# A change to a kernel

A Trainium2 kernel in Tile for eight cores. Each change is traced through the code before it is run; then its result is given, and at the end why.

## The inputs

From the reference program:

~~~python
kernel_name = 'mk_prb_d1_jaxref_r4_de97dd'
_drawn_inputs = setup_float32
def setup_float32(seed: int=0):
    np.random.seed(seed)
    _w = jnp.asarray
    def _L0_attn_setup():
        import jax, jax.numpy as jnp
        import numpy as np
        D_IN = 256
        D_OUT = 256
        key = jax.random.key(0)
        kx, kq, kk, kv = jax.random.split(key, 4)
        B, S = (4, 512)
        scale = 1.0 / np.sqrt(D_IN)
        return {'x': jax.random.normal(kx, (B, S, D_IN), dtype=jnp.float32), 'Wq': jax.random.normal(kq, (D_IN, D_OUT), dtype=jnp.float32) * scale, 'Wk': jax.random.normal(kk, (D_IN, D_OUT), dtype=jnp.float32) * scale, 'Wv': jax.random.normal(kv, (D_IN, D_OUT), dtype=jnp.float32) * scale}
    _L0_attn_in = _L0_attn_setup()
    def _L0_ffn_setup():
        import jax, jax.numpy as jnp
        import numpy as np
        DMODEL = 256
        N_EXPERTS = 16
        EXPERT_SIZE = 64
        K = 4
        key = jax.random.key(0)
        k1, k2, k3, k4 = jax.random.split(key, 4)
        std_sel = 1.0 / np.sqrt(DMODEL)
        std_val = 1.0 / np.sqrt(N_EXPERTS * EXPERT_SIZE)
        return {'x': jax.random.normal(k1, (4, 512, DMODEL), dtype=jnp.float32), 'expert_sel': jax.random.normal(k2, (N_EXPERTS, DMODEL), dtype=jnp.float32) * std_sel, 'keys': jax.random.normal(k3, (N_EXPERTS, DMODEL, EXPERT_SIZE), dtype=jnp.float32) * std_sel, 'values': jax.random.normal(k4, (N_EXPERTS, EXPERT_SIZE, DMODEL), dtype=jnp.float32) * std_val, 'route_scale': jnp.ones((1,), dtype=jnp.float32)}
    _L0_ffn_in = _L0_ffn_setup()
    _d = {'L0_attn_x': _L0_attn_in['x'], 'L0_attn_Wq': _L0_attn_in['Wq'], 'L0_attn_Wk': _L0_attn_in['Wk'], 'L0_attn_Wv': _L0_attn_in['Wv'], 'L0_ffn_expert_sel': _L0_ffn_in['expert_sel'], 'L0_ffn_keys': _L0_ffn_in['keys'], 'L0_ffn_values': _L0_ffn_in['values'], 'L0_ffn_route_scale': _L0_ffn_in['route_scale']}
    _x0 = _d['L0_attn_x']
    _d['L0_attn_x'] = jax.random.normal(jax.random.fold_in(jax.random.key(0), 1), (16, 1024, 256), dtype=_x0.dtype)
    del _x0
    return _d
def setup_float32(seed=0):
    import zlib
    import numpy as np
    out = dict(_drawn_inputs(seed))
    spreads = {}
    factors = {}
    for name, (base, spread) in spreads.items():
        noise = np.random.default_rng([zlib.crc32(name.encode()), seed]).standard_normal(out[name].shape)
        drawn = base * np.exp(spread * noise) if base else spread * noise
        out[name] = jnp.asarray(drawn.astype(out[name].dtype))
    for name, factor in factors.items():
        out[name] = (out[name] * factor).astype(out[name].dtype)
    return out
def setup_inputs():
    return {k: jnp.asarray(v).astype(jnp.bfloat16) for k, v in setup_float32(0).items()}
~~~

## The kernel

This version passes the check below.

~~~python
import concourse.bass as bass
import concourse.tile as tile
from concourse import mybir
from concourse.libnrt import (
    PhysicalAddress,
    get_dma_mask_from_physical,
    logical_to_physical_core_id,
)
from concourse.masks import make_identity
BF = mybir.dt.bfloat16
F32 = mybir.dt.float32
I32 = mybir.dt.int32
ACT = mybir.ActivationFunctionType
OP = mybir.AluOpType
AX = mybir.AxisListType
ET = mybir.EngineType
P = 128
D = 256
S = 1024
NB = 2
NT = 16
NE = 16
EPS = 1e-5
SCALE = 1.0 / 16.0
SIGMA8_LIMIT = 4.2**8
CHUNKS = tuple((a, 2) for a in range(0, 6, 2)) + tuple((a, 1) for a in range(6, 16))
def input_shard_spec():
    return {"L0_attn_x": (("core_a", "core_b", "hbm"), None, None)}
def kernel(tc, ins, outs):
    nc = tc.nc
    x_in = ins["L0_attn_x"]
    out = outs[0]
    with (
        tc.sbuf_pool(name="recv", bufs=1) as rp,
        tc.sbuf_pool(name="const", bufs=1) as cp,
        tc.sbuf_pool(name="main", bufs=1) as mp,
        tc.sbuf_pool(name="work", bufs=2) as wp,
        tc.tile_pool(name="dram", bufs=1, space=bass.MemoryType.DRAM) as dp,
        tc.psum_pool(name="ps", bufs=1) as pp,
    ):
        recv = [
            rp.tile([P, 8, nt, D], BF, name=f"recv{c}")
            for c, (_, nt) in enumerate(CHUNKS)
        ]
        with tc.collective(
            replica_groups=[list(range(8))],
            shared_outs=[r[:] for r in recv],
            sems=len(CHUNKS),
        ) as cc:
            with tc.manual_schedule(engines={ET.PE, ET.Activation, ET.DVE, ET.Pool}):
                body(tc, nc, ins, x_in, out, cp, mp, wp, dp, pp, recv, cc)
def body(tc, nc, ins, x_in, out, cp, mp, wp, dp, pp, recv, cc):
    def bank(tag, bufs, shape=(P, 512), dtype=F32, name=None):
        return pp.tile(list(shape), dtype, tag=tag, bufs=bufs, name=name or f"ps_{tag}")
    wq = cp.tile([P, 2, D], BF, name="wq")
    wk = cp.tile([P, 2, D], BF, name="wk")
    wv = cp.tile([P, 2, D], BF, name="wv")
    xs = mp.tile([P, NT, D], BF, name="xs")
    ksb = cp.tile([P, 2, NE, 64], BF, name="ksb")
    vsb = cp.tile([P, 8, D], BF, name="vsb")
    sel = cp.tile([NE, D], BF, name="sel")
    rsc = cp.tile([P, 1], BF, name="rsc")
    xr = x_in.rearrange("b (t p) d -> p (b t) d", p=P)
    warm = cp.tile([P, 512], BF, name="warm")
    ones = cp.tile([P, 1], F32, name="ones")
    half = cp.tile([P, 4], F32, name="half")
    dume = cp.tile([P, 1], F32, name="dume")
    nc.vector.memset(ones[:], 1.0)
    nc.scalar.activation(dume[:], ones[:], ACT.Exp)
    nc.vector.memset(warm[:], 0.0)
    nc.vector.memset(half[:], -0.5)
    nc.sync.dma_start(out=xs[:, 0:2, :], in_=xr[:, 0:2, :])
    nc.scalar.dma_start(out=wq[:], in_=ins["L0_attn_Wq"].rearrange("(k p) e -> p k e", p=P))
    nc.sync.dma_start(out=xs[:, 2:4, :], in_=xr[:, 2:4, :])
    nc.scalar.dma_start(out=wk[:], in_=ins["L0_attn_Wk"].rearrange("(k p) e -> p k e", p=P))
    nc.sync.dma_start(out=xs[:, 4:8, :], in_=xr[:, 4:8, :])
    nc.sync.dma_start(out=sel[:], in_=ins["L0_ffn_expert_sel"][:, :])
    nc.sync.dma_start(out=wv[:], in_=ins["L0_attn_Wv"].rearrange("(k p) e -> p k e", p=P))
    keys = ins["L0_ffn_keys"]
    for k in range(2):
        nc.sync.dma_start(
            out=ksb[:, k, :, :],
            in_=keys[:, k * P : (k + 1) * P, :].rearrange("e p h -> p e h"),
        )
    nc.sync.dma_start(out=xs[:, 8:12, :], in_=xr[:, 8:12, :])
    nc.sync.dma_start(out=xs[:, 12:16, :], in_=xr[:, 12:16, :])
    nc.sync.dma_start(out=rsc[:], in_=ins["L0_ffn_route_scale"][:].partition_broadcast(P))
    nc.sync.dma_start(
        out=vsb[:],
        in_=ins["L0_ffn_values"].rearrange("e h d -> (e h) d").rearrange("(k p) d -> p k d", p=P),
    )
    ident = cp.tile([P, P], BF, name="ident")
    make_identity(nc, ident[:])
    tri = cp.tile([P, P], BF, name="tri")
    nc.gpsimd.memset(tri[:], 1.0)
    nc.gpsimd.affine_select(
        out=tri[:], in_=tri[:], compare_op=OP.is_ge, fill=0.0, base=0, pattern=[[1, P]], channel_multiplier=-1
    )
    negm = cp.tile([P, P], F32, name="negm")
    nc.gpsimd.memset(negm[:], 0.0)
    nc.gpsimd.affine_select(
        out=negm[:], in_=negm[:], compare_op=OP.is_ge, fill=-3.0e38, base=0,
        pattern=[[-1, P]], channel_multiplier=1,
    )
    vaug = mp.tile([P, NT, 258], BF, name="vaug")
    nc.gpsimd.memset(vaug[:, :, 256:257], 1.0)
    def spin(n):
        pw = bank("o", 1, name="pw")
        for _ in range(n):
            nc.tensor.matmul(pw[:], warm[:, 0:P], warm[:], start=True, stop=True)
    xnT = mp.tile([P, 2, NT * P], BF, name="xnT")
    xk1 = mp.tile([P, NT * P], BF, name="xk1")
    zT = mp.tile([P, 2, NT * P], BF, name="zT")
    mv = mp.tile([P, NT, 2], F32, name="mv")
    st6 = mp.tile([P, NT, 6], F32, name="st6")
    rstd = mp.tile([P, NT], F32, name="rstd")
    nmr = mp.tile([P, NT], F32, name="nmr")
    ac = cp.tile([P, 2, D], BF, name="ac")
    selT = cp.tile([P, 2, NE], BF, name="selT")
    xns, pts, es, gts, lgs = {}, {}, {}, {}, {}
    gsb = mp.tile([P, 8, NT * P], BF, name="gsb")
    def stats(g, lo=0, hi=4):
        for t in range(4 * g + lo, 4 * g + hi):
            nc.vector.bn_stats(st6[:, t, :], xs[:, t, :])
        for t in range(4 * g + lo, 4 * g + hi):
            nc.vector.bn_aggr(mv[:, t, :], st6[:, t, :])
    def scale(g):
        sl = slice(4 * g, 4 * g + 4)
        ve = wp.tile([P, 4], F32, name="ve", tag="ve")
        nc.vector.tensor_scalar(ve[:], mv[:, sl, 1], EPS, None, OP.add)
        nc.gpsimd.tensor_tensor(rstd[:, sl], ve[:], half[:], OP.pow)
    def norm(g):
        sl = slice(4 * g, 4 * g + 4)
        nc.vector.scalar_tensor_tensor(nmr[:, sl], mv[:, sl, 0], -1.0, rstd[:, sl], OP.mult, OP.mult)
        xn = wp.tile([P, 4, D], BF, name="xn", tag="xn")
        xns[g] = xn
        for i in range(4):
            t = 4 * g + i
            sc, bi = rstd[:, t : t + 1], nmr[:, t : t + 1]
            if i < 2:
                nc.vector.tensor_scalar(xn[:, i, :], xs[:, t, :], sc, bi, OP.mult, OP.add)
            elif i == 2 and g == 0:
                nc.scalar.activation(xn[:, i, :], xs[:, t, :], ACT.Identity, scale=sc, bias=bi)
            else:
                nc.gpsimd.tensor_scalar(xn[:, i, :], xs[:, t, :], sc, bi, OP.mult, OP.add)
    def trans(g):
        xn = xns.pop(g)
        pt = bank("h", 3, (P, 2, 512), BF, name="ptx")
        pts[g] = pt
        for i in range(4):
            for k in range(2):
                nc.tensor.transpose(pt[:, k, i * P : (i + 1) * P], xn[:, i, k * P : (k + 1) * P], ident[:])
    def trans_out(g):
        pt = pts.pop(g)
        q = slice(g * 512, g * 512 + 512)
        nc.scalar.copy(xnT[:, 0, q], pt[:, 0, :])
        nc.vector.tensor_copy(xnT[:, 1, q], pt[:, 1, :])
        nc.gpsimd.tensor_copy(xk1[:, q], xnT[:, 1, q])
        nc.gpsimd.memset(xk1[0:1, q], 1.0)
    def evac(eng, dst, src):
        if eng == "v":
            nc.vector.tensor_copy(dst, src)
        else:
            nc.scalar.copy(dst, src)
    def zproj(g, m, eng=None):
        q = slice(g * 512, g * 512 + 512)
        pz = bank("s", 3, name="pz")
        for k in range(2):
            nc.tensor.matmul(pz[:], ac[:, k, m * P : (m + 1) * P], xnT[:, k, q], start=k == 0, stop=k == 1)
        evac(eng, zT[:, m, q], pz[:])
    def vproj(g, j, eng=None):
        if j == 0:
            lgs[g] = bank("f", 1, (P, 4, NE), name="lgp")
            if g % 2 == 0:
                es[g // 2] = wp.tile([P, 8, NE], F32, name="sige", tag="sige")
        lgp = lgs[g]
        pv = bank("s", 3, (P, 2, D), name="pv")
        for i in range(2):
            t = 4 * g + 2 * j + i
            for k in range(2):
                xT = xnT[:, k, t * P : (t + 1) * P]
                nc.tensor.matmul(lgp[:, 2 * j + i, :], xT, selT[:, k, :], start=k == 0, stop=k == 1)
                nc.tensor.matmul(pv[:, i, :], xT, wv[:, k, :], start=k == 0, stop=k == 1)
        t = 4 * g + 2 * j
        if j == 1:
            h = 4 * (g % 2)
            nc.scalar.activation(es[g // 2][:, h : h + 4, :], lgp[:], ACT.Exp, scale=-1.0)
        evac(eng, vaug[:, t : t + 2, 0:D], pv[:])
    gst = {}
    def gate_a(b):
        e = es.pop(b)
        prob = wp.tile([P, 8, NE], F32, name="prob", tag="prob")
        nc.vector.tensor_scalar(e[:], e[:], 1.0, None, OP.add)
        nc.vector.reciprocal(prob[:], e[:])
        gst[b] = [prob, wp.tile([P, 8, 8], F32, name="top", tag="top")]
    def gate_b(b):
        prob, top = gst[b]
        rest = wp.tile([P, 8, NE], F32, name="rest", tag="rest")
        for t in range(8):
            nc.vector.max(top[:, t, :], prob[:, t, :])
        ssum = wp.tile([P, 8], F32, name="ssum", tag="ssum")
        nc.vector.tensor_reduce(ssum[:], top[:, :, 0:4], AX.X, OP.add)
        nc.vector.memset(top[:, :, 4:8], -1.0)
        gst[b] += [rest, ssum]
    def gate_c(b):
        prob, top, rest, ssum = gst[b]
        nc.vector.tensor_scalar(ssum[:], ssum[:], 1e-9, None, OP.max)
        rs = wp.tile([P, 8], F32, name="rs", tag="rs")
        nc.vector.reciprocal(rs[:], ssum[:])
        for t in range(8):
            nc.vector.match_replace(rest[:, t, :], top[:, t, :], prob[:, t, :], 0.0)
        nc.vector.tensor_scalar(rs[:], rs[:], rsc[:], None, OP.mult)
        nc.vector.tensor_tensor(prob[:], prob[:], rest[:], OP.subtract)
        gt = wp.tile([P, NE, 8], BF, name="gt", tag="gt")
        gts[b] = gt
        nc.vector.tensor_tensor(
            gt[:].rearrange("p e t -> p t e"), prob[:], rs[:].unsqueeze(2).to_broadcast([P, 8, NE]), OP.mult
        )
    def gate_out(b):
        gt = gts.pop(b)
        pg = bank("f", 1, (P, P), BF, name="pg")
        nc.tensor.transpose(pg[:], gt[:].rearrange("p e t -> p (e t)"), ident[:])
        gT = wp.tile([P, P], BF, name="gT", tag="gT")
        nc.vector.tensor_copy(gT[:], pg[:])
        gd = dp.tile([P, P], BF, name=f"gd{b}")
        nc.sync.dma_start(out=gd[:], in_=gT[:])
        gv = gd[:].rearrange("(r o t) q -> o r (t q)", o=2, t=8)
        for h in range(2):
            for o in range(2):
                nc.sync.dma_start(
                    out=gsb[64 * o : 64 * o + 64, :, b * S + h * 512 : b * S + h * 512 + 512],
                    in_=gv[o, :, h * 512 : h * 512 + 512].partition_broadcast(64),
                )
    hrs = {}
    def ffn1(g, m, on_dve=False):
        ph = bank("h", 3, name="ph")
        for k in range(2):
            nc.tensor.matmul(
                ph[:], ksb[:, k, 2 * m : 2 * m + 2, :].rearrange("p e h -> p (e h)"),
                xnT[:, k, g * 512 : g * 512 + 512], start=k == 0, stop=k == 1,
            )
        hr = wp.tile([P, 512], BF, name="hr", tag=f"hr{g % 2}", bufs=8)
        hrs[g, m] = hr
        if on_dve:
            nc.vector.tensor_scalar(hr[:], ph[:], 0.0, None, OP.max)
        else:
            nc.scalar.activation(hr[:], ph[:], ACT.Relu)
    def gating(g, m):
        gh = gsb[:, m, g * 512 : g * 512 + 512]
        nc.vector.tensor_tensor(gh, hrs.pop((g, m))[:], gh, OP.mult)
    def fallback(b):
        with tc.If(okv == 0):
            mx = wp.tile([P, 8, 2], F32, name="mx", tag="mx", bufs=1)
            for i in range(8):
                q0 = b * S + i * P
                ncols = (i + 1) * P
                for c in range(2):
                    w = min(512, ncols - c * 512)
                    if w <= 0:
                        nc.vector.tensor_copy(mx[:, i, 1:2], mx[:, i, 0:1])
                        continue
                    ps = bank("s", 3, name="psm")
                    for k in range(2):
                        nc.tensor.matmul(
                            ps[:, 0:w], zT[:, k, q0 : q0 + P],
                            xnT[:, k, b * S + c * 512 : b * S + c * 512 + w], start=k == 0, stop=k == 1,
                        )
                    if c * 512 + w == ncols:
                        nc.vector.tensor_tensor(ps[:, w - P : w], ps[:, w - P : w], negm[:], OP.add)
                    nc.vector.tensor_reduce(mx[:, i, c : c + 1], ps[:, 0:w], AX.X, OP.max)
            mb = wp.tile([P, 8], F32, name="mb", tag="mb", bufs=1)
            nc.vector.tensor_tensor(mb[:], mx[:, :, 0], mx[:, :, 1], OP.max)
            mneg = wp.tile([P, 8], BF, name="mneg", tag="mneg", bufs=1)
            nc.vector.tensor_scalar(mneg[:], mb[:], -1.0, None, OP.mult)
            for h in range(2):
                pm = bank("f", 1, name="pm")
                for i in range(4):
                    nc.tensor.matmul(
                        pm[0:1, i * P : (i + 1) * P], mneg[:, 4 * h + i : 4 * h + i + 1], ident[:], start=True, stop=True
                    )
                nc.vector.tensor_copy(zT[0:1, 1, b * S + h * 512 : b * S + h * 512 + 512], pm[0:1, :])
    pps, xfs = {}, {}
    def scores(g, j):
        b, hf = divmod(g, 2)
        if g not in pps:
            pps[g] = wp.tile([P, 8, 512], BF, name="ptile", tag="ptile")
        pt = pps[g]
        lo = max(hf * 512, j * P)
        w = hf * 512 + 512 - lo
        ps = bank("s", 3, name="psc")
        q0 = b * S + lo
        k0 = b * S + j * P
        nc.tensor.matmul(ps[:, 0:w], xnT[:, 0, k0 : k0 + P], zT[:, 0, q0 : q0 + w], start=True, stop=False)
        nc.tensor.matmul(ps[:, 0:w], xk1[:, k0 : k0 + P], zT[:, 1, q0 : q0 + w], start=False, stop=True)
        off = lo - hf * 512
        nc.scalar.activation(pt[:, j, off : off + w], ps[:, 0:w], ACT.Exp, scale=SCALE)
        if j * P >= hf * 512:
            diag = pt[:, j, off : off + P]
            if g < 2:
                nc.gpsimd.affine_select(
                    out=diag, in_=diag, compare_op=OP.is_ge, fill=0.0, base=0, pattern=[[1, P]], channel_multiplier=-1
                )
            else:
                nc.vector.tensor_tensor(diag, diag, tri[:], OP.mult)
    def ffn2(g, i):
        t = 4 * g + i
        pf = bank("f", 1, (P, D), name="pff")
        for m in range(8):
            nc.tensor.matmul(pf[:], gsb[:, m, t * P : (t + 1) * P], vsb[:, m, :], start=m == 0, stop=m == 7)
        xf = wp.tile([P, D], F32, name="xf", tag="xf", bufs=3)
        nc.vector.tensor_tensor(xf[:], xs[:, t, :], pf[:], OP.add)
        xfs[t] = xf
    def pv_part(g, i):
        b, hf = divmod(g, 2)
        pt = pps[g]
        t = 4 * g + i
        n = 4 * hf + i + 1
        po = bank("o", 1, (P, 257), name="po")
        for j in range(n):
            nc.tensor.matmul(
                po[:], pt[:, j, i * P : (i + 1) * P], vaug[:, b * 8 + j, 0:257], start=j == 0, stop=j == n - 1
            )
        rl = wp.tile([P, 1], F32, name="rl", tag="rl")
        nc.vector.reciprocal(rl[:], po[:, 256:257])
        c = next(n for n, (a, k) in enumerate(CHUNKS) if a <= t < a + k)
        a, nt = CHUNKS[c]
        nc.vector.scalar_tensor_tensor(recv[c][:, 0, t - a, :], po[:, 0:D], rl[:], xfs.pop(t)[:], OP.mult, OP.add)
        if t == a + nt - 1:
            ship(c)
    outv = out.rearrange("(r b) s d -> b s r d", b=2)
    def ship(c):
        a, nt = CHUNKS[c]
        for arm in tc.SwitchCoreId([ET.Pool, ET.SP], n=128):
            rank = arm.logical % 8
            base = arm.logical - rank
            dst = PhysicalAddress.from_phys(
                logical_to_physical_core_id(base, arm.node_id_4), node_id=arm.node_id_4
            )
            if rank:
                cc.remote_dma(
                    recv[c][:, rank, :, :], recv[c][:, 0, :, :], remote_sem=cc.sems[c],
                    pid=dst.pnc, routing_id=dst.rid,
                    dma_engine_mask=get_dma_mask_from_physical(arm.pa.phys, dst.phys),
                )
            else:
                if c == 0:
                    cc.wait_entry_barrier(synchronizes=[recv[0][:]])
                inc = sum(
                    bin(
                        get_dma_mask_from_physical(
                            logical_to_physical_core_id(base + r, arm.node_id_4), dst.phys
                        )
                    ).count("1")
                    for r in range(1, 8)
                )
                cc.wait_inc(cc.sems[c], inc, acquire=[recv[c][:, 1:8, :, :]])
                for t in range(a, a + nt):
                    b, i = divmod(t, 8)
                    nc.sync.dma_start(
                        out=outv[b, i * P : (i + 1) * P, :, :], in_=recv[c][:, :, t - a, :]
                    )
    def interleave(*lists):
        n = max(len(x) for x in lists)
        done = [0] * len(lists)
        for s in range(n):
            for x, work in enumerate(lists):
                while done[x] * n < (s + 1) * len(work):
                    work[done[x]]()
                    done[x] += 1
    spin(5)
    wt = []
    for nm, w in (("q", wq), ("k", wk)):
        pt = bank("h", 3, (P, 2, D), BF, name=f"pt{nm}")
        for e in range(2):
            for k in range(2):
                nc.tensor.transpose(pt[:, e, k * P : (k + 1) * P], w[:, k, e * P : (e + 1) * P], ident[:])
        t = cp.tile([P, 2, D], BF, name=f"w{nm}T")
        nc.scalar.copy(t[:], pt[:])
        wt.append(t)
    wqT, wkT = wt
    stats(0)
    scale(0)
    stats(1, 0, 2)
    spin(2)
    pa = bank("s", 3, (P, 2, D), name="pa")
    for k in range(2):
        for e in range(2):
            nc.tensor.matmul(pa[:, k, :], wqT[:, e, k * P : (k + 1) * P], wkT[:, e, :], start=e == 0, stop=e == 1)
    acol = cp.tile([P, 2], F32, name="acol")
    nc.scalar.mul(acol[:], pa[:, :, 128], -1.0)
    for k in range(2):
        nc.scalar.activation(ac[:, k, :], pa[:, k, :], ACT.Identity, bias=acol[:, k : k + 1])
    norm(0)
    a_bf = cp.tile([P, 2, D], BF, name="a_bf")
    nc.vector.tensor_copy(a_bf[:], pa[:])
    pselT = bank("f", 1, (P, 2, NE), BF, name="pselT")
    for k in range(2):
        nc.tensor.transpose(pselT[:, k, :], sel[:, k * P : (k + 1) * P], ident[:NE, :NE])
    spin(2)
    trans(0)
    nc.vector.tensor_copy(selT[:], pselT[:])
    trans_out(0)
    stats(1, 2, 4)
    scale(1)
    gram = cp.tile([P, 2, D], BF, name="gram")
    junk = cp.tile([P, 2, D], BF, name="junk")
    ssq = cp.tile([P, 1], F32, name="ssq")
    okf = cp.tile([1, 1], I32, name="okf")
    def square(src):
        pb = bank("s", 3, (P, 2, D), name="pb")
        for m in range(2):
            for k in range(2):
                nc.tensor.matmul(pb[:, m, :], src[:, k, m * P : (m + 1) * P], src[:, k, :], start=k == 0, stop=k == 1)
        return pb
    def flag():
        pf = bank("o", 1, (P, 512), name="pf")
        nc.tensor.matmul(pf[0:1, 0:1], ssq[:], ones[:], start=True, stop=True)
        nc.vector.tensor_scalar(okf[:], pf[0:1, 0:1], SIGMA8_LIMIT, None, OP.is_le)
    pb = square(a_bf)
    zproj(0, 0)
    zproj(0, 1, "v")
    nc.vector.tensor_copy(gram[:], pb[:])
    norm(1)
    vproj(0, 0)
    vproj(0, 1, "v")
    pb = square(gram)
    trans(1)
    trans_out(1)
    nc.scalar.activation(junk[:], pb[:], ACT.Square, accum_out=ssq[:])
    ffn1(0, 0)
    ffn1(0, 1)
    stats(2)
    scale(2)
    zproj(1, 0)
    zproj(1, 1, "v")
    ffn1(0, 2, True)
    vproj(1, 0)
    vproj(1, 1)
    flag()
    norm(2)
    ffn1(0, 3)
    ffn1(0, 4)
    okv = nc.values_load(okf[:], engines=[ET.PE, ET.DVE], min_val=0, max_val=1)
    fallback(0)
    gate_a(0)
    gate_b(0)
    gate_c(0)
    ffn1(0, 5)
    scores(0, 0)
    ffn1(0, 6)
    scores(0, 1)
    trans(2)
    ffn1(0, 7)
    scores(0, 2)
    gate_out(0)
    trans_out(2)
    interleave(
        [lambda: scores(0, 3), lambda: zproj(2, 0), lambda: zproj(2, 1), lambda: vproj(2, 0), lambda: vproj(2, 1)],
        [lambda m=m: ffn1(1, m, m % 2 == 0) for m in range(5)],
        [lambda: stats(3), lambda: scale(3), lambda: None, lambda: norm(3)],
    )
    trans(3)
    scores(1, 0)
    scores(1, 1)
    trans_out(3)
    scores(1, 2)
    zproj(3, 0)
    zproj(3, 1, "v")
    ffn1(1, 5)
    vproj(3, 0)
    vproj(3, 1)
    interleave(
        [lambda j=j: scores(1, j) for j in range(3, 8)],
        [lambda: gate_a(1), lambda: gate_b(1), lambda: gate_c(1)],
        [lambda: None, lambda: None] + [lambda m=m: gating(0, m) for m in range(8)],
        [lambda m=m: ffn1(1, m) for m in range(6, 8)],
    )
    gate_out(1)
    fallback(1)
    interleave(
        [f for i in range(4) for f in (lambda i=i: ffn2(0, i), lambda i=i: pv_part(0, i))],
        [lambda m=m: ffn1(2, m) for m in range(8)],
        [lambda m=m: gating(1, m) for m in range(8)],
    )
    interleave(
        [lambda j=j: scores(2, j) for j in range(4)] + [lambda m=m: ffn1(3, m) for m in range(8)],
        [f for i in range(4) for f in (lambda i=i: ffn2(1, i), lambda i=i: pv_part(1, i))],
        [lambda: None] * 4 + [lambda m=m: gating(2, m) for m in range(8)],
    )
    interleave(
        [lambda j=j: scores(3, j) for j in range(8)],
        [f for i in range(4) for f in (lambda i=i: ffn2(2, i), lambda i=i: pv_part(2, i))],
        [lambda m=m: gating(3, m) for m in range(8)],
    )
    for i in range(4):
        ffn2(3, i)
        pv_part(3, i)
~~~

## The check

Each version is built for the chip and then run in the instruction-level simulator with its race detector on. The run must end, and the outputs must be finite and agree with the reference within bounds. A version can fail by a data race, a semaphore race, a deadlock, NaN or inf, wrong values, a read of memory that it has not written, or a refusal by the build. The simulator fills memory that was never written with NaN and refuses most reads of bytes that still belong to an earlier tile. Tile gives a tile its slot at its first write; tiles of one tag take their slots in the order in which the code first writes them, while other ready work may be reordered; a deadlock over slots is found when the kernel is built.

## Change 1, to the kernel above

~~~diff
--- before.py
+++ after.py
@@ -153,8 +153,11 @@
     def trans_out(g):
         pt = pts.pop(g)
         q = slice(g * 512, g * 512 + 512)
-        nc.scalar.copy(xnT[:, 0, q], pt[:, 0, :])
-        nc.vector.tensor_copy(xnT[:, 1, q], pt[:, 1, :])
+        if g >= 2:
+            nc.vector.tensor_copy(xnT[:, :, q], pt[:])
+        else:
+            nc.scalar.copy(xnT[:, 0, q], pt[:, 0, :])
+            nc.vector.tensor_copy(xnT[:, 1, q], pt[:, 1, :])
         nc.gpsimd.tensor_copy(xk1[:, q], xnT[:, 1, q])
         nc.gpsimd.memset(xk1[0:1, q], 1.0)
     def evac(eng, dst, src):
@@ -171,8 +174,6 @@
     def vproj(g, j, eng=None):
         if j == 0:
             lgs[g] = bank("f", 1, (P, 4, NE), name="lgp")
-            if g % 2 == 0:
-                es[g // 2] = wp.tile([P, 8, NE], F32, name="sige", tag="sige")
         lgp = lgs[g]
         pv = bank("s", 3, (P, 2, D), name="pv")
         for i in range(2):
@@ -183,54 +184,50 @@
                 nc.tensor.matmul(pv[:, i, :], xT, wv[:, k, :], start=k == 0, stop=k == 1)
         t = 4 * g + 2 * j
         if j == 1:
-            h = 4 * (g % 2)
-            nc.scalar.activation(es[g // 2][:, h : h + 4, :], lgp[:], ACT.Exp, scale=-1.0)
+            es[g] = wp.tile([P, 4, NE], F32, name="sige", tag="sige")
+            nc.scalar.activation(es[g][:], lgp[:], ACT.Exp, scale=-1.0)
         evac(eng, vaug[:, t : t + 2, 0:D], pv[:])
     gst = {}
-    def gate_a(b):
-        e = es.pop(b)
-        prob = wp.tile([P, 8, NE], F32, name="prob", tag="prob")
+    def gate_a(g):
+        e = es.pop(g)
+        prob = wp.tile([P, 4, NE], F32, name="prob", tag="prob")
         nc.vector.tensor_scalar(e[:], e[:], 1.0, None, OP.add)
         nc.vector.reciprocal(prob[:], e[:])
-        gst[b] = [prob, wp.tile([P, 8, 8], F32, name="top", tag="top")]
-    def gate_b(b):
-        prob, top = gst[b]
-        rest = wp.tile([P, 8, NE], F32, name="rest", tag="rest")
-        for t in range(8):
+        gst[g] = prob
+    def gate_b(g):
+        prob = gst[g]
+        top = wp.tile([P, 4, 8], F32, name="top", tag="top")
+        rest = wp.tile([P, 4, NE], F32, name="rest", tag="rest")
+        for t in range(4):
             nc.vector.max(top[:, t, :], prob[:, t, :])
-        ssum = wp.tile([P, 8], F32, name="ssum", tag="ssum")
+        ssum = wp.tile([P, 4], F32, name="ssum", tag="ssum")
         nc.vector.tensor_reduce(ssum[:], top[:, :, 0:4], AX.X, OP.add)
         nc.vector.memset(top[:, :, 4:8], -1.0)
-        gst[b] += [rest, ssum]
-    def gate_c(b):
-        prob, top, rest, ssum = gst[b]
         nc.vector.tensor_scalar(ssum[:], ssum[:], 1e-9, None, OP.max)
-        rs = wp.tile([P, 8], F32, name="rs", tag="rs")
+        for t in range(4):
+            nc.vector.match_replace(rest[:, t, :], top[:, t, :], prob[:, t, :], 0.0)
+        rs = wp.tile([P, 4], F32, name="rs", tag="rs")
         nc.vector.reciprocal(rs[:], ssum[:])
-        for t in range(8):
-            nc.vector.match_replace(rest[:, t, :], top[:, t, :], prob[:, t, :], 0.0)
+        nc.vector.tensor_tensor(prob[:], prob[:], rest[:], OP.subtract)
         nc.vector.tensor_scalar(rs[:], rs[:], rsc[:], None, OP.mult)
-        nc.vector.tensor_tensor(prob[:], prob[:], rest[:], OP.subtract)
-        gt = wp.tile([P, NE, 8], BF, name="gt", tag="gt")
-        gts[b] = gt
+        gt = wp.tile([P, NE, 4], BF, name="gt", tag="gt")
+        gts[g] = gt
         nc.vector.tensor_tensor(
-            gt[:].rearrange("p e t -> p t e"), prob[:], rs[:].unsqueeze(2).to_broadcast([P, 8, NE]), OP.mult
+            gt[:].rearrange("p e t -> p t e"), prob[:], rs[:].unsqueeze(2).to_broadcast([P, 4, NE]), OP.mult
         )
-    def gate_out(b):
-        gt = gts.pop(b)
-        pg = bank("f", 1, (P, P), BF, name="pg")
+    def gate_out(g):
+        gt = gts.pop(g)
+        pg = bank("o", 1, (64, P), BF, name="pg")
         nc.tensor.transpose(pg[:], gt[:].rearrange("p e t -> p (e t)"), ident[:])
-        gT = wp.tile([P, P], BF, name="gT", tag="gT")
+        gT = wp.tile([64, P], BF, name="gT", tag="gT")
         nc.vector.tensor_copy(gT[:], pg[:])
-        gd = dp.tile([P, P], BF, name=f"gd{b}")
+        gd = dp.tile([64, P], BF, name=f"gd{g}")
         nc.sync.dma_start(out=gd[:], in_=gT[:])
-        gv = gd[:].rearrange("(r o t) q -> o r (t q)", o=2, t=8)
-        for h in range(2):
-            for o in range(2):
-                nc.sync.dma_start(
-                    out=gsb[64 * o : 64 * o + 64, :, b * S + h * 512 : b * S + h * 512 + 512],
-                    in_=gv[o, :, h * 512 : h * 512 + 512].partition_broadcast(64),
-                )
+        gv = gd[:].rearrange("(r o t) q -> o r (t q)", o=2, t=4)
+        for o in range(2):
+            nc.sync.dma_start(
+                out=gsb[64 * o : 64 * o + 64, :, g * 512 : g * 512 + 512], in_=gv[o].partition_broadcast(64)
+            )
     hrs = {}
     def ffn1(g, m, on_dve=False):
         ph = bank("h", 3, name="ph")
@@ -438,50 +435,55 @@
     vproj(1, 1)
     flag()
     norm(2)
+    gate_a(0)
     ffn1(0, 3)
     ffn1(0, 4)
+    gate_b(0)
     okv = nc.values_load(okf[:], engines=[ET.PE, ET.DVE], min_val=0, max_val=1)
     fallback(0)
-    gate_a(0)
-    gate_b(0)
-    gate_c(0)
     ffn1(0, 5)
     scores(0, 0)
     ffn1(0, 6)
     scores(0, 1)
+    gate_out(0)
     trans(2)
     ffn1(0, 7)
+    gate_a(1)
     scores(0, 2)
-    gate_out(0)
     trans_out(2)
+    gate_b(1)
     interleave(
         [lambda: scores(0, 3), lambda: zproj(2, 0), lambda: zproj(2, 1), lambda: vproj(2, 0), lambda: vproj(2, 1)],
-        [lambda m=m: ffn1(1, m, m % 2 == 0) for m in range(5)],
-        [lambda: stats(3), lambda: scale(3), lambda: None, lambda: norm(3)],
-    )
+        [lambda m=m: ffn1(1, m) for m in range(5)],
+        [lambda: stats(3), lambda: scale(3), lambda: gate_out(1), lambda: norm(3)],
+    )
+    scores(1, 0)
     trans(3)
-    scores(1, 0)
+    gate_a(2)
     scores(1, 1)
     trans_out(3)
+    ffn1(1, 5, True)
+    gate_b(2)
     scores(1, 2)
     zproj(3, 0)
     zproj(3, 1, "v")
-    ffn1(1, 5)
+    ffn1(1, 6, True)
     vproj(3, 0)
+    gate_out(2)
     vproj(3, 1)
     interleave(
         [lambda j=j: scores(1, j) for j in range(3, 8)],
-        [lambda: gate_a(1), lambda: gate_b(1), lambda: gate_c(1)],
-        [lambda: None, lambda: None] + [lambda m=m: gating(0, m) for m in range(8)],
-        [lambda m=m: ffn1(1, m) for m in range(6, 8)],
-    )
-    gate_out(1)
-    fallback(1)
+        [lambda m=m: gating(0, m) for m in range(8)],
+        [lambda: ffn1(1, 7)],
+    )
+    gate_a(3)
     interleave(
         [f for i in range(4) for f in (lambda i=i: ffn2(0, i), lambda i=i: pv_part(0, i))],
         [lambda m=m: ffn1(2, m) for m in range(8)],
-        [lambda m=m: gating(1, m) for m in range(8)],
-    )
+        [lambda: gate_b(3), lambda: gate_out(3), lambda: None, lambda: None],
+        [lambda: None] * 4 + [lambda m=m: gating(1, m) for m in range(8)],
+    )
+    fallback(1)
     interleave(
         [lambda j=j: scores(2, j) for j in range(4)] + [lambda m=m: ffn1(3, m) for m in range(8)],
         [f for i in range(4) for f in (lambda i=i: ffn2(1, i), lambda i=i: pv_part(1, i))],
~~~

### Trace

1. The diff, hunk by hunk.
   - `trans_out`: for g >= 2, one DVE copy of `pt` (tag h) into both halves of `xnT`.
   - `vproj`: `sige` becomes `[P, 4, NE]`, one per g, created at j == 1.
   - `gate_a`, `gate_b`: work per group of four token tiles. `gate_c` is folded into `gate_b`.
   - `gate_out`: `pg` moves from tag f to tag o at `(64, P)`, `gT` and `gd` become `[64, P]`, and two broadcast DMAs replace four.
   - Main order: gates run four times, `fallback(1)` moves after the first `ffn2(0)`/`pv_part(0)` interleave, some `ffn1(1, m)` change engine, and `scores(1, 0)` precedes `trans(3)`.

2. `nc.vector.tensor_copy(xnT[:, :, q], pt[:])`. Source is bf16 `(P, 2, 512)`, 2048 bytes, one bank. The destination steps 2048 elements in dim 1 inside the tile's own row. The Trainium skill's PSUM page allows VectorE reads of any dtype, and the write goes to SBUF. Pool then reads `xnT[:, 1, q]`, which the same copy writes. Closed.

3. `sige`, two slots. First writes in code order: `vproj(0,1)`, `(1,1)`, `(2,1)`, `(3,1)`. Does g = 2 find a free slot? Its last reader for g = 0 is `gate_a(0)`, placed after `norm(2)`, long before `vproj(2,1)`. For g = 3 it is `gate_a(1)`, before `trans_out(2)`. ACT writes all 4 x 16 columns from `lgp` before `gate_a(g)` reads. Calls confirm it: `gate_a(2)` follows the interleave that ends with `vproj(2,1)`, and `gate_a(3)` follows `vproj(3,1)`.

4. `gate_b`. `max` writes `top[:, t, 0:8]` for t = 0..3, `ssum` reads 0:4, then `memset(top[:, :, 4:8], -1.0)`, then `match_replace` writes all of `rest`. The memset precedes the match in the code, so only the top four are replaced by 0. `prob - rest` keeps those four. Is any name left undefined after the merge? `gst[g] = prob`, `top`, `rest`, `ssum` and `rs` are all made locally, and no call to `gate_c` remains. `rsc` arrives by an early DMA, and Tile adds that wait. The tags prob, top, rest, ssum, rs and gt have two slots; each old tile has its last reader before two newer ones are first written.

5. `gate_out` indices. `gt` is `[P, NE, 4]`, so column = 4e + t. The transpose gives `pg[64, 128]`, bf16 in and out, with the 128 x 128 identity. In `gd`, row 4e + t with e = 2r + o splits as `(r o t)` = 8 x 2 x 4 = 64. Then `gv[o]` is `[8, 512]`: r steps 1024 elements and `(t q)` runs 512 contiguous. The target is `gsb[64*o : 64*o+64, :, g*512 : g*512+512]`, with r as m.
   `ffn1` uses `ksb[:, k, 2*m : 2*m+2, :]`, so experts 2m and 2m+1 lie on partitions 0-63 and 64-127, matching o. Token t*128 + q within the group matches the column order. Last trip, g = 3: columns 1536..2047, the end of `gsb`. Four names gd0..gd3 hold 16 KiB each in DRAM. Correct values.

6. Tag o, one bank. Users in code order: spins, `flag`, pg0, pg1, pg2, then po and pg3 mixed. Can two be open at once? Each `pg` has one PE write followed directly by its DVE copy; each `po` is written, read by `reciprocal` and by `scalar_tensor_tensor`, all inside `pv_part`. No other o user sits inside either span. Moving off f matters at `gate_out(2)`, which lies between `vproj(3,0)` and `vproj(3,1)` while `lgp` holds the f bank. Since `pg` takes o, that cycle does not form. Banks remain 3 + 3 + 1 + 1 = 8.

7. First interleave with the new `gate_out(1)`: lengths 5, 5, 4, n = 5. The third list runs `stats(3)` at s = 0, `scale(3)` at 1, `gate_out(1)` at 2, `norm(3)` at 3. `gate_b(1)` came before, and `trans(3)` comes after. During `lgp` for g = 2 (s = 3 to 4) nothing else takes f. Good.

8. Interleave A: n = 12 from `[None]*4` + 8 gatings. `gate_b(3)` runs at s = 0 and `gate_out(3)` when 12 < 4(s+1), so at s = 3. The first list runs `ffn2(0,0)` at s = 0, `pv_part(0,0)` at 1, `ffn2(0,1)` at 3, `pv_part(0,1)` at 4. Chunk 0 covers t = 0 and 1, so `ship(0)` is traced after `gate_out(3)`.
   SP is not under the manual schedule. Could rank 0's SP, held in `cc.wait_inc`, block the `gsb` loads for ever? Other ranks' chunk 0 needs `gsb` group 0, attention group 0 and their own local work, none of it from rank 0's group 3. Even in the other order the wait ends and the loads follow. `gating(3)` waits for them in interleave C. No cycle.

9. Who writes gating's inputs? `gating(0)` follows `gate_out(0)`, `gating(1)` in A follows `gate_out(1)`, `gating(2)` in B follows `gate_out(2)`, and `gating(3)` in C follows `gate_out(3)`. `ffn2(1)` starts in B after all of `gating(1)` in A, and `ffn2(0)` follows the interleave with eight `gating(0)`. The `hr1` slots: m = 0..4 in the first interleave, 5 and 6 on DVE, 7 in the next; eight tiles in eight slots. `ffn1(2)` reuses `hr0` after `gating(0)`; `ffn1(3)` reuses `hr1` in B after `gating(1)` ended in A.

10. `fallback(1)`. It rewrites `zT[0:1, 1, 1024:2048]`. The first readers are `scores(2, j)` in B, traced after it. Its reads, `zT` and `xnT` of groups 2 and 3, are complete by `zproj(3,1)` and `trans_out(3)`. Its banks s and f: the last `pff` is read by `xf` before, and the scores' banks are drained by ACT. It now follows `ship(0)` and `ship(1)`; those switch Pool and SP, while `okv` lives on PE and DVE. `fallback(0)` sits after `gate_b(0)`, leaving only `gt` live across the branch, and `gate_out(0)` comes after. No conflict.

11. Slots of tag h around the moved calls. `trans(2)` holds one, `ffn1(0,7)` takes another, then `trans_out(2)` frees the first; three slots suffice. Between `trans(3)` and `trans_out(3)` only `gate_a(2)` and `scores(1,1)` run. `ptile`: `scores(2,0)` needs the slot of group 0, freed by `pv_part(0,3)` at the end of A.

12. Weighing. No index, slot order or moved read fails. The riskiest new access is `pg` in the single o bank next to `po` in interleave A; it is closed by `nc.vector.tensor_copy(gT[:], pg[:])` standing directly behind the transpose. Some doubt stays on SP order around the ships and on the branch placed after them. The forecast is that the version passes.

Verdict before the run: it passes the check (chance of passing: 86 in 100).

### Result

The version passed the check.

## Why change 1 passed

A near version deadlocked:

~~~text
concourse.bass_interp.DeadlockException: Deadlock detected!
Tile pg_756 (needed by I-757, InstMatmult from kernel.py::221) is waiting for a slot of tag 'f' of pool 'ps' (bufs=1); all of that tag's slots are held by lgp_745.
If the tiles on a line above must be live at the same time, raise bufs= for their tag or give some of them another tag.
Core 0, ins I-759, InstTensorCopy from kernel.py::223 deadlocked waiting for instruction I-757, InstMatmult from kernel.py::221 to complete in instruction I-759
Core 0, ins I-761, InstDMACopy from kernel.py::225 deadlocked waiting for instruction I-759, InstTensorCopy from kernel.py::223 to complete in instruction I-761
[cut]
~~~

From that version to this one:

~~~diff
--- before.py
+++ after.py
@@ -218,5 +218,5 @@
     def gate_out(g):
         gt = gts.pop(g)
-        pg = bank("f", 1, (64, P), BF, name="pg")
+        pg = bank("o", 1, (64, P), BF, name="pg")
         nc.tensor.transpose(pg[:], gt[:].rearrange("p e t -> p (e t)"), ident[:])
         gT = wp.tile([64, P], BF, name="gT", tag="gT")
~~~

The place where the new gating could most easily break is `gate_out(2)`, issued between `vproj(3, 0)` and `vproj(3, 1)`. There `lgs[g] = bank("f", 1, (P, 4, NE), name="lgp")` holds the only f bank: `vproj(3, 0)` has written part of it, and its last reader, the `ACT.Exp` activation, comes only at j == 1 in `vproj(3, 1)`.

The line that keeps it right is `pg = bank("o", 1, (64, P), BF, name="pg")`. The o bank is free there: the earlier `pg` tiles are drained by `nc.vector.tensor_copy(gT[:], pg[:])`, and `po` comes later.

The near version has `bank("f", ...)` in that line. Its message says that `pg_756` waits for a slot of tag `f`, all held by `lgp_745`, and that the copy and DMA behind the transpose wait in turn. The message does not give the group; the rest of the near version is the printed code, and there `gate_out(2)` is the only call that takes an f bank while an `lgp` is open, so it is that one. The transpose would stand on PE ahead of the matmuls of `vproj(3, 1)` that must finish `lgp`, under `manual_schedule`. The rule is from the message and the code: under `manual_schedule`, a tag with `bufs=1` cannot serve a tile whose first write stands on its engine ahead of work that the last reader of the tile that holds the slot depends on.

On a chip. No chip run of this version is shown, and a pass in the simulator leaves that open.

The trace in hindsight. The forecast was right. Step 6 decided it: it named `gate_out(2)` between the two `vproj(3, ...)` calls and the f bank held by `lgp`, which is the near version's deadlock. Step 7 checked the same for `gate_out(1)`, which runs before `vproj(2,0)`.

Step 8 counts interleave A correctly: eight entries over n = 12 run while done*12 < 8(s+1), so the first four fall at s = 0, 1, 3 and 4.

The interleave A length of 12 also stands. Step 8 is false where it has SP "held in `cc.wait_inc`": that call by default executes nothing and holds no engine, and later accesses to the acquired part of `recv[c]`, here the stores to `outv`, wait for the count. The pass shows that no deadlock came of it.

Step 10 is false in "leaving only `gt` live across the branch": `vproj(1, 1)` has already written the `sige` tile of group 1, which `gate_a(1)` reads after `fallback(0)`, and the `xn` tile of `norm(2)` is live there too. Step 3 is loose on the first interleave: its last call is `ffn1(1, 4)`, directly behind `vproj(2, 1)`. Neither slip changes the forecast.

To carry over. When, under `manual_schedule`, a producer and consumer pair of a one-slot PSUM tag is called between the two halves of another user of that tag, check whether the earlier tile's last reader comes only in the second half and depends on work there on the producer's engine; if so the new tile needs another tag or a further slot, or the call must move.
